# A change to a kernel

A Trainium2 kernel in Tile. Each change is traced through the code before it is run; then its result is given, and at the end why.

## The kernel

This version passes the check below.

~~~python
from contextlib import ExitStack
import concourse.bass as bass
import concourse.tile as tile
from concourse import mybir
from concourse.masks import make_identity
from concourse._compat import with_exitstack
FP = mybir.dt.float32
I32 = mybir.dt.int32
AF = mybir.ActivationFunctionType
ALU = mybir.AluOpType
AX = mybir.AxisListType
PSUM = bass.MemoryType.PSUM
DRAM = bass.MemoryType.DRAM
PE = mybir.EngineType.PE
DVE = mybir.EngineType.DVE
P = 128
LN_EPS = 1e-5
L2_EPS = 1e-12
@with_exitstack
def titans_moe_kernel(
    ctx: ExitStack,
    tc: tile.TileContext,
    x, Wq, Wk, Wv, conv_q, conv_k, conv_v, W_init, ln_gamma, ln_beta, Wg, Wo,
    Wr, br, W1, b1, g1, be1, W2, b2,
    out,
):
    nc = tc.nc
    B, L, D = x.shape
    N = B * L
    H = W_init.shape[1]
    DK = W_init.shape[2]
    E = Wr.shape[1]
    KS = conv_q.shape[1]
    HALO = KS - 1
    BLK = 512
    NB = N // BLK
    BPB = L // BLK
    NC = BLK // P
    NTT = N // P
    HH = H // 2
    NS = (2 * N + E * (P - 1)) // P
    xf = x.rearrange("b l d -> (b l) d")
    of = out.rearrange("b l d -> (b l) d")
    const = ctx.enter_context(tc.tile_pool(name="const", bufs=1))
    keep = ctx.enter_context(tc.tile_pool(name="keep", bufs=1))
    dram = ctx.enter_context(tc.tile_pool(name="dram", bufs=1, space=DRAM))
    xn_d = dram.tile([N, D], FP, name="xn_d")
    slot_d = dram.tile([P * NS, 1], I32, name="slot_d")
    ys_d = dram.tile([P * NS, D], FP, name="ys_d")
    ident = const.tile([P, P], FP, name="ident")
    make_identity(nc, ident)
    nhalf = const.tile([P, P], FP, name="nhalf")
    nc.gpsimd.memset(nhalf, -0.5)
    blk = [keep.tile([P, 2 * BLK], FP, name=f"blk{i}") for i in range(NB)]
    xnT = [t.rearrange("p (a t) -> p a t", a=2) for t in blk]
    res = [t.rearrange("p (c d) -> p c d", c=NC) for t in blk]
    tok = const.tile([P, NTT], I32, name="tok")
    nc.gpsimd.iota(tok, pattern=[[P, NTT]], base=0, channel_multiplier=1)
    addr_i = const.tile([P, 2, NTT], I32, name="addr_i")
    pos_i = const.tile([P, 2, NTT], I32, name="pos_i")
    wts = const.tile([P, 2, NTT], FP, name="wts")
    et_i = const.tile([1, NS], I32, name="et_i")
    g1T = const.tile([P, E, 4], FP, name="g1T")
    with ExitStack() as ph:
        rp = ph.enter_context(tc.tile_pool(name="rt", bufs=1))
        logit = rp.tile([P, NTT, E], FP, name="logit")
        with ExitStack() as ph1:
            lp = ph1.enter_context(tc.tile_pool(name="ln", bufs=3))
            ptr = ph1.enter_context(tc.tile_pool(name="ptr", bufs=4, space=PSUM))
            plg = ph1.enter_context(tc.tile_pool(name="plg", bufs=2, space=PSUM))
            wr = rp.tile([P, 2, E], FP, name="wr")
            nc.scalar.dma_start(out=wr, in_=Wr.rearrange("(a p) e -> p a e", p=P))
            brb = rp.tile([P, E], FP, name="brb")
            nc.scalar.dma_start(out=brb, in_=br.partition_broadcast(P))
            zero_i = rp.tile([P, NS], I32, name="zero_i")
            nc.gpsimd.memset(zero_i, 0)
            nc.scalar.dma_start(
                out=slot_d.rearrange("(p s) o -> p (s o)", p=P), in_=zero_i
            )
            for i in range(NB):
                rows = bass.ts(i, BLK)
                xt = lp.tile([P, NC, D], FP, name="xt")
                nc.sync.dma_start(
                    out=xt, in_=xf[rows, :].rearrange("(c p) d -> p c d", p=P)
                )
                st = lp.tile([P, NC, 6], FP, name="st")
                mv = lp.tile([P, NC, 2], FP, name="mv")
                for c in range(NC):
                    nc.vector.bn_stats(st[:, c, :], xt[:, c, :])
                    nc.vector.bn_aggr(mv[:, c, :], st[:, c, :])
                ve = lp.tile([P, NC], FP, name="ve")
                nc.vector.tensor_scalar(ve, mv[:, :, 1], LN_EPS, None, ALU.add)
                rs = lp.tile([P, NC], FP, name="rs")
                nc.gpsimd.tensor_tensor(rs, ve, nhalf[:, :NC], ALU.pow)
                xn = lp.tile([P, NC, D], FP, name="xn")
                for c in range(NC):
                    nc.vector.tensor_scalar(
                        xn[:, c, :], xt[:, c, :], mv[:, c, 0:1], rs[:, c : c + 1],
                        ALU.subtract, ALU.mult,
                    )
                nc.sync.dma_start(
                    out=xn_d[rows, :].rearrange("(c p) d -> p c d", p=P), in_=xn
                )
                for a in range(2):
                    pt = ptr.tile([P, BLK], FP, name="pt")
                    for c in range(NC):
                        nc.tensor.transpose(
                            pt[:, bass.ts(c, P)], xn[:, c, bass.ts(a, P)], ident
                        )
                    nc.scalar.copy(xnT[i][:, a, :], pt)
                pl = plg.tile([P, NC, E], FP, name="pl")
                for c in range(NC):
                    for a in range(2):
                        nc.tensor.matmul(
                            pl[:, c, :], xnT[i][:, a, bass.ts(c, P)], wr[:, a, :],
                            start=(a == 0), stop=(a == 1),
                        )
                nc.vector.tensor_tensor(
                    logit[:, bass.ts(i, NC), :], pl,
                    brb.unsqueeze(1).to_broadcast([P, NC, E]), ALU.add,
                )
        with ExitStack() as ph2:
            qp = ph2.enter_context(tc.tile_pool(name="rs", bufs=1))
            prt = ph2.enter_context(tc.tile_pool(name="prt", bufs=1, space=PSUM))
            def big(name):
                return qp.tile([P, NTT, E], FP, name=name)
            def small(name):
                return qp.tile([P, NTT], FP, name=name)
            def over_e(t):
                return t.unsqueeze(2).to_broadcast([P, NTT, E])
            iom = qp.tile([P, E], FP, name="iom")
            nc.gpsimd.iota(
                iom, pattern=[[1, E]], base=-E, channel_multiplier=0,
                allow_small_or_imprecise_dtypes=True,
            )
            iomb = iom.unsqueeze(1).to_broadcast([P, NTT, E])
            def first_max(src, name):
                m = small(f"m{name}")
                nc.vector.tensor_reduce(m, src, AX.X, ALU.max)
                t = big("t")
                nc.vector.tensor_tensor(t, src, over_e(m), ALU.is_equal)
                nc.vector.tensor_tensor(t, t, iomb, ALU.mult)
                ix = small(f"ix{name}")
                nc.vector.tensor_reduce(ix, t, AX.X, ALU.min)
                oh = big(f"oh{name}")
                nc.vector.tensor_tensor(oh, iomb, over_e(ix), ALU.is_equal)
                return m, oh
            m1, oh1 = first_max(logit, "1")
            l2 = big("l2")
            nc.vector.scalar_tensor_tensor(l2, oh1, -3.0e38, logit, ALU.mult, ALU.add)
            m2, oh2 = first_max(l2, "2")
            ex = big("t")
            nc.vector.tensor_tensor(ex, logit, over_e(m1), ALU.subtract)
            nc.scalar.activation(ex, ex, AF.Exp)
            e2 = small("e2")
            nc.vector.tensor_tensor(e2, m2, m1, ALU.subtract)
            nc.scalar.activation(e2, e2, AF.Exp)
            sm = small("sm")
            nc.vector.tensor_reduce(sm, ex, AX.X, ALU.add)
            p1 = small("p1")
            nc.vector.reciprocal(p1, sm)
            p2 = small("p2")
            nc.vector.tensor_tensor(p2, e2, p1, ALU.mult)
            den = small("den")
            nc.vector.tensor_tensor(den, p1, p2, ALU.add)
            nc.vector.tensor_scalar(den, den, 1e-9, None, ALU.max)
            rden = small("rden")
            nc.vector.reciprocal(rden, den)
            nc.vector.tensor_tensor(wts[:, 0, :], p1, rden, ALU.mult)
            nc.vector.tensor_tensor(wts[:, 1, :], p2, rden, ALU.mult)
            msk = big("l2")
            nc.vector.tensor_tensor(msk, oh1, oh2, ALU.add)
            ones = qp.tile([P, P], FP, name="ones")
            nc.gpsimd.memset(ones, 1.0)
            tri = qp.tile([P, P], FP, name="tri")
            nc.gpsimd.affine_select(
                out=tri, in_=ones, pattern=[[1, P]], compare_op=ALU.is_gt,
                fill=0.0, base=0, channel_multiplier=-1,
            )
            ppre = prt.tile([P, NTT, E], FP, name="ppre")
            ptot = prt.tile([P, NTT, E], FP, name="ptot")
            hb = NTT // 2
            for w, dst in ((tri, ppre), (ones, ptot)):
                for j in range(2):
                    nc.tensor.matmul(
                        dst[:, bass.ts(j, hb), :], w, msk[:, bass.ts(j, hb), :],
                        start=True, stop=True,
                    )
            tot = big("tot")
            nc.scalar.copy(tot, ptot)
            def scan(src, n, mk):
                cur, s, r = src, 1, 0
                while s < n:
                    nxt = mk(r)
                    nc.vector.tensor_copy(nxt[:, 0:s], cur[:, 0:s])
                    nc.vector.tensor_tensor(
                        nxt[:, s:n], cur[:, s:n], cur[:, 0 : n - s], ALU.add
                    )
                    cur, s, r = nxt, 2 * s, r + 1
                return cur
            inc = scan(tot, NTT, lambda r: big(("sa", "sb")[r % 2]))
            pos = big("pos")
            nc.vector.tensor_tensor(pos, inc, tot, ALU.subtract)
            nc.vector.tensor_tensor(pos, pos, ppre, ALU.add)
            cnt = qp.tile([P, E], FP, name="cnt")
            nc.vector.tensor_copy(cnt, inc[:, NTT - 1, :])
            io64 = qp.tile([P, NTT], FP, name="io64")
            nc.gpsimd.iota(
                io64, pattern=[[P, NTT]], base=0, channel_multiplier=0,
                allow_small_or_imprecise_dtypes=True,
            )
            cmpt = qp.tile([P, E, NTT], FP, name="cmpt")
            nc.vector.tensor_tensor(
                cmpt, cnt.unsqueeze(2).to_broadcast([P, E, NTT]),
                io64.unsqueeze(1).to_broadcast([P, E, NTT]), ALU.is_gt,
            )
            nt = qp.tile([P, E], FP, name="nt")
            nc.vector.tensor_reduce(nt, cmpt, AX.X, ALU.add)
            tend = scan(nt, E, lambda r: qp.tile([P, E], FP, name=f"te{r}"))
            base = qp.tile([P, E], FP, name="base")
            nc.vector.tensor_tensor(base, tend, nt, ALU.subtract)
            nc.vector.tensor_scalar(base, base, float(P), None, ALU.mult)
            nc.vector.tensor_tensor(
                pos, pos, base.unsqueeze(1).to_broadcast([P, NTT, E]), ALU.add
            )
            posf = qp.tile([P, 2, NTT], FP, name="posf")
            for k, oh in enumerate((oh1, oh2)):
                t = big("t")
                nc.vector.tensor_tensor(t, pos, oh, ALU.mult)
                nc.vector.tensor_reduce(posf[:, k, :], t, AX.X, ALU.add)
            nc.vector.tensor_copy(pos_i, posf)
            lo = qp.tile([P, 2, NTT], I32, name="lo")
            nc.vector.tensor_scalar(lo, pos_i, P - 1, None, ALU.bitwise_and)
            hi = qp.tile([P, 2, NTT], I32, name="hi")
            nc.vector.tensor_scalar(hi, pos_i, 7, None, ALU.logical_shift_right)
            nc.vector.scalar_tensor_tensor(
                addr_i, lo, float(NS), hi, ALU.mult, ALU.add
            )
            ios = qp.tile([1, NS], FP, name="ios")
            nc.gpsimd.iota(
                ios, pattern=[[1, NS]], base=0, channel_multiplier=0,
                allow_small_or_imprecise_dtypes=True,
            )
            le = qp.tile([1, NS, E], FP, name="le")
            nc.vector.tensor_tensor(
                le, ios.unsqueeze(2).to_broadcast([1, NS, E]),
                tend[0:1, :].unsqueeze(1).to_broadcast([1, NS, E]), ALU.is_ge,
            )
            et = qp.tile([1, NS], FP, name="et")
            nc.vector.tensor_reduce(et, le, AX.X, ALU.add)
            nc.vector.tensor_scalar(et_i, et, float(E - 1), None, ALU.min)
    with ExitStack() as ph:
        ac = ph.enter_context(tc.tile_pool(name="ac", bufs=1))
        bp = ph.enter_context(tc.tile_pool(name="bp", bufs=2))
        cp = ph.enter_context(tc.tile_pool(name="cp", bufs=2))
        pmm = ph.enter_context(tc.tile_pool(name="pmm", bufs=3, space=PSUM))
        psc = ph.enter_context(tc.tile_pool(name="psc", bufs=1, space=PSUM))
        po = ph.enter_context(tc.tile_pool(name="po", bufs=1, space=PSUM))
        wT = {}
        for n, w in (("k", Wk), ("q", Wq), ("v", Wv), ("g", Wg), ("o", Wo)):
            wl = bp.tile([P, 2, D], FP, name="wl")
            nc.scalar.dma_start(out=wl, in_=w.rearrange("(o p) i -> p o i", p=P))
            pw = pmm.tile([P, BLK], FP, name="mm")
            for a in range(2):
                for o in range(2):
                    nc.tensor.transpose(
                        pw[:, a * D + o * P : a * D + (o + 1) * P],
                        wl[:, o, bass.ts(a, P)], ident,
                    )
            wT[n] = ac.tile([P, 2, D], FP, name=f"w{n}T")
            nc.scalar.copy(wT[n].rearrange("p a o -> p (a o)"), pw)
        cw = {}
        for n, w in (("q", conv_q), ("k", conv_k), ("v", conv_v)):
            cw[n] = ac.tile([P, 2, KS], FP, name=f"c{n}")
            nc.scalar.dma_start(out=cw[n], in_=w.rearrange("(a p) j -> p a j", p=P))
            nc.vector.tensor_scalar(
                cw[n][:, :, KS - 1], cw[n][:, :, KS - 1], 1.0, None, ALU.add
            )
        gb = ac.tile([P, 2], FP, name="gb")
        for j, w in enumerate((ln_gamma, ln_beta)):
            for h in range(HH):
                nc.scalar.dma_start(
                    out=gb[bass.ts(h, DK), j : j + 1], in_=w.rearrange("(d o) -> d o", o=1)
                )
        bd = ac.tile([P, P], FP, name="bd")
        nc.gpsimd.memset(bd, 1.0)
        bd3 = bd.rearrange("p (h d) -> p h d", d=DK)
        nc.gpsimd.affine_select(
            out=bd3, in_=bd3, pattern=[[-DK, HH], [0, DK]], compare_op=ALU.is_ge,
            fill=0.0, base=0, channel_multiplier=1,
        )
        nc.gpsimd.affine_select(
            out=bd3, in_=bd3, pattern=[[DK, HH], [0, DK]], compare_op=ALU.is_ge,
            fill=0.0, base=DK - 1, channel_multiplier=-1,
        )
        hm = ac.tile([P, HH], FP, name="hm")
        nc.vector.tensor_copy(hm, bd3[:, :, 0])
        par = ac.tile([P, 2], FP, name="par")
        hm2 = hm.rearrange("p (r j) -> p j r", j=2)
        nc.vector.tensor_reduce(par, hm2, AX.X, ALU.add)
        cz = ac.tile([P, P], FP, name="cz")
        nc.gpsimd.memset(cz, 1.0)
        nc.gpsimd.affine_select(
            out=cz, in_=cz, pattern=[[1, P]], compare_op=ALU.is_ge,
            fill=0.0, base=0, channel_multiplier=-1,
        )
        czb = cz.unsqueeze(1).to_broadcast([P, 4, P])
        bdb = bd.unsqueeze(1).to_broadcast([P, 2, P])
        s0 = ac.tile([P, 2, P], FP, name="s0")
        nc.gpsimd.memset(s0, 0.0)
        for h in range(H):
            r = (h % HH) * DK
            nc.scalar.dma_start(
                out=s0[r : r + DK, h // HH, r : r + DK], in_=W_init[0, h]
            )
        A = {}
        raw_prev = {}
        def project(i, n):
            a_ = A.setdefault(i, {})
            first = i % BPB == 0
            if n == "g":
                gT = bp.tile([P, 2, BLK], FP, name="gT")
                a_["g"] = gT
            else:
                raw = bp.tile([P, 2, HALO + BLK], FP, name="raw", bufs=4)
                if first:
                    nc.gpsimd.memset(raw[:, :, 0:HALO], 0.0)
                else:
                    nc.gpsimd.tensor_copy(
                        raw[:, :, 0:HALO], raw_prev[n][:, :, BLK : BLK + HALO]
                    )
                raw_prev[n] = raw
                zT = bp.tile([P, 2, BLK], FP, name=f"{n}T")
                a_[n] = zT
                if n == "q":
                    qm = bp.tile([P, 2, 2, BLK], FP, name="qm")
                    a_["qm"] = qm
            for o in range(2):
                pp = pmm.tile([P, BLK], FP, name="mm")
                for a in range(2):
                    nc.tensor.matmul(
                        pp, wT[n][:, a, bass.ts(o, P)], xnT[i][:, a, :],
                        start=(a == 0), stop=(a == 1),
                    )
                if n == "g":
                    nc.scalar.copy(gT[:, o, :], pp)
                    continue
                nc.scalar.copy(raw[:, o, HALO:], pp)
                acc = bp.tile([P, BLK], FP, name="acc")
                nc.scalar.activation(
                    acc, pp, AF.Copy, scale=cw[n][:, o, KS - 1 : KS]
                )
                for j in range(KS - 1):
                    nc.vector.scalar_tensor_tensor(
                        acc, raw[:, o, j : j + BLK], cw[n][:, o, j : j + 1], acc,
                        ALU.mult, ALU.add,
                    )
                nc.scalar.activation(zT[:, o, :], acc, AF.Silu)
                if n == "q":
                    for j in range(2):
                        nc.scalar.activation(
                            qm[:, o, j, :], acc, AF.Silu, scale=par[:, j : j + 1]
                        )
        def norms(i):
            a_ = A[i]
            pn = pmm.tile([P, NC, 2, H], FP, name="mm")
            for z, n in enumerate("qk"):
                sq = bp.tile([P, 2, BLK], FP, name="sq")
                for o in range(2):
                    nc.scalar.activation(sq[:, o, :], a_[n][:, o, :], AF.Square)
                    for c in range(NC):
                        nc.tensor.matmul(
                            pn[:, c, z, bass.ts(o, HH)], sq[:, o, bass.ts(c, P)], hm,
                            start=True, stop=True,
                        )
            ss = bp.tile([P, NC, 2, H], FP, name="ss")
            nc.vector.tensor_scalar(ss, pn, L2_EPS, None, ALU.add)
            rn = bp.tile([P, NC, 2, H], FP, name="rn")
            nc.gpsimd.tensor_tensor(
                rn.rearrange("p c z h -> p (c z h)"),
                ss.rearrange("p c z h -> p (c z h)"),
                nhalf[:, : NC * 2 * H], ALU.pow,
            )
            a_["rn"] = rn
        G = {}
        def heads(t):
            return t.rearrange("p (h d) -> p h d", d=DK)
        def over_d(t):
            return t.unsqueeze(2).to_broadcast([P, H, DK])
        def scores(g):
            i, c = divmod(g, NC)
            a_, cols = A[i], bass.ts(g % NC, P)
            pt = pmm.tile([P, BLK], FP, name="mm")
            for z, n in enumerate("kv"):
                for o in range(2):
                    nc.tensor.transpose(
                        pt[:, z * D + o * P : z * D + (o + 1) * P],
                        a_[n][:, o, cols], ident,
                    )
            kt = cp.tile([P, D], FP, name="kt")
            nc.scalar.copy(kt, pt[:, 0:D])
            vt = cp.tile([P, D], FP, name="vt")
            nc.vector.tensor_tensor(
                heads(vt), heads(pt[:, D : 2 * D]), over_d(a_["rn"][:, c, 1, :]),
                ALU.mult,
            )
            ps = [psc.tile([P, 2, 2, P], FP, name=f"sc{r}") for r in range(4)]
            for o in range(2):
                for r in range(4):
                    rows = bass.ts(r, 32)
                    nc.tensor.matmul(
                        ps[r][:, o], a_["k"][rows, o, cols], a_["qm"][rows, o, :, cols],
                        start=True, stop=True,
                    )
            sm = []
            for r in range(4):
                s = cp.tile([P, 2, 2, P], FP, name=f"sm{r}")
                nc.vector.tensor_tensor(
                    s.rearrange("p o j q -> p (o j) q"),
                    ps[r].rearrange("p o j q -> p (o j) q"), czb, ALU.mult,
                )
                sm.append(s)
            G[g] = {"kt": kt, "vt": vt, "sm": sm}
        state = {}
        def mix(g):
            i, c = divmod(g, NC)
            a_, cols, d_ = A[i], bass.ts(c, P), G[g]
            in_seq = g % (BPB * NC)
            s = s0 if in_seq == 0 else state["s"]
            pso = po.tile([P, D], FP, name="pso")
            for o in range(2):
                nc.tensor.matmul(
                    pso[:, bass.ts(o, P)], a_["q"][:, o, cols], s[:, o, :],
                    start=True, stop=False,
                )
                for h in range(HH):
                    hc = bass.ts(o * HH + h, DK)
                    nc.tensor.matmul(
                        pso[:, hc], d_["sm"][h // 2][:, o, h % 2, :], d_["vt"][:, hc],
                        start=False, stop=(h == HH - 1),
                    )
            if in_seq < BPB * NC - 1:
                pu = pmm.tile([P, 2, P], FP, name="mm")
                for o in range(2):
                    nc.tensor.matmul(
                        pu[:, o, :], d_["kt"][:, bass.ts(o, P)], d_["vt"][:, bass.ts(o, P)],
                        start=True, stop=True,
                    )
                up = cp.tile([P, 2, P], FP, name="up")
                nc.vector.tensor_tensor(up, pu, bdb, ALU.mult)
                s2 = cp.tile([P, 2, P], FP, name="s")
                nc.gpsimd.tensor_tensor(s2, s, up, ALU.add)
                state["s"] = s2
            ot = cp.tile([P, D], FP, name="ot")
            nc.vector.tensor_tensor(
                heads(ot), heads(pso), over_d(a_["rn"][:, c, 0, :]), ALU.mult
            )
            su = cp.tile([P, H], FP, name="su")
            nc.vector.tensor_reduce(su, heads(ot), AX.X, ALU.add)
            oc = cp.tile([P, D], FP, name="oc")
            nc.vector.scalar_tensor_tensor(
                heads(oc), over_d(su), -1.0 / DK, heads(ot), ALU.mult, ALU.add
            )
            sq = cp.tile([P, D], FP, name="osq")
            nc.scalar.activation(sq, oc, AF.Square)
            va = cp.tile([P, H], FP, name="va")
            nc.vector.tensor_reduce(va, heads(sq), AX.X, ALU.add)
            nc.vector.tensor_scalar(va, va, 1.0 / DK, LN_EPS, ALU.mult, ALU.add)
            rs = cp.tile([P, H], FP, name="ors")
            nc.gpsimd.tensor_tensor(rs, va, nhalf[:, :H], ALU.pow)
            on = cp.tile([P, D], FP, name="on")
            nc.vector.tensor_tensor(heads(on), heads(oc), over_d(rs), ALU.mult)
            d_["on"] = on
        def project_out(g):
            i, c = divmod(g, NC)
            a_, cols, d_ = A[i], bass.ts(c, P), G.pop(g)
            pt = pmm.tile([P, 2, P], FP, name="mm")
            for o in range(2):
                nc.tensor.transpose(pt[:, o, :], d_["on"][:, bass.ts(o, P)], ident)
            oT = cp.tile([P, 2, P], FP, name="oT")
            nc.scalar.activation(
                oT, pt, AF.Identity, bias=gb[:, 1:2], scale=gb[:, 0:1]
            )
            og = cp.tile([P, 2, P], FP, name="og")
            nc.vector.tensor_tensor(og, oT, a_["g"][:, :, cols], ALU.mult)
            py = pmm.tile([P, D], FP, name="mm")
            for o in range(2):
                nc.tensor.matmul(
                    py, og[:, o, :], wT["o"][:, o, :], start=(o == 0), stop=(o == 1)
                )
            nc.vector.tensor_tensor(res[i][:, c, :], py, a_["x"][:, c, :], ALU.add)
            if c == NC - 1:
                del A[i]
        def stage(i, part):
            if part == 0:
                project(i, "k")
            elif part == 1:
                project(i, "q")
                norms(i)
            elif part == 2:
                project(i, "v")
            else:
                project(i, "g")
                xr = bp.tile([P, NC, D], FP, name="xr")
                nc.sync.dma_start(
                    out=xr,
                    in_=xf[bass.ts(i, BLK), :].rearrange("(c p) d -> p c d", p=P),
                )
                A[i]["x"] = xr
        for part in range(4):
            stage(0, part)
        for g in range(NTT + 2):
            if g < NTT:
                scores(g)
                for k in range(2):
                    nc.gpsimd.indirect_dma_start(
                        out=slot_d[:, :],
                        out_offset=bass.IndirectOffsetOnAxis(
                            ap=addr_i[:, k, g : g + 1], axis=0
                        ),
                        in_=tok[:, g : g + 1],
                        in_offset=None,
                    )
            if 1 <= g <= NTT:
                mix(g - 1)
            if g >= 2:
                project_out(g - 2)
            if g // NC + 1 < NB:
                stage(g // NC + 1, g % NC)
    with ExitStack() as ph:
        wp = ph.enter_context(tc.tile_pool(name="wp", bufs=1))
        mp = ph.enter_context(tc.tile_pool(name="mp", bufs=3))
        px = ph.enter_context(tc.tile_pool(name="px", bufs=2, space=PSUM))
        phh = ph.enter_context(tc.tile_pool(name="phh", bufs=2, space=PSUM))
        w1 = wp.tile([P, E, 2 * D], FP, name="w1")
        w2 = wp.tile([P, E, 2 * D], FP, name="w2")
        eg = E // 4
        for t, w in ((w1, W1), (w2, W2)):
            for j in range(4):
                es = bass.ts(j, eg)
                eng = nc.sync if j % 2 == 0 else nc.scalar
                eng.dma_start(
                    out=t[:, es, :].rearrange("p e (a o) -> p e a o", a=2),
                    in_=w[es].rearrange("e (a p) o -> p e a o", p=P),
                )
        b1b = wp.tile([P, E, D], FP, name="b1b")
        nc.sync.dma_start(
            out=b1b.rearrange("p e o -> p (e o)"),
            in_=b1.rearrange("e o -> (e o)").partition_broadcast(P),
        )
        b2b = wp.tile([P, E, D], FP, name="b2b")
        nc.scalar.dma_start(
            out=b2b.rearrange("p e o -> p (e o)"),
            in_=b2.rearrange("e o -> (e o)").partition_broadcast(P),
        )
        gl = wp.tile([E, 2, D], FP, name="gl")
        nc.sync.dma_start(out=gl[:, 0, :], in_=g1)
        nc.sync.dma_start(out=gl[:, 1, :], in_=be1)
        pg = px.tile([P, 4, E], FP, name="xT")
        for j in range(2):
            for a in range(2):
                nc.tensor.transpose(
                    pg[:, 2 * j + a, :], gl[:, j, bass.ts(a, P)], ident[:E, :E]
                )
        nc.vector.tensor_copy(g1T.rearrange("p e j -> p j e"), pg)
        slots = wp.tile([P, NS], I32, name="slots")
        nc.sync.dma_start(out=slots, in_=slot_d.rearrange("(p s) o -> p (s o)", p=P))
        M = {}
        def up(t):
            e_pe, e_v = (
                nc.values_load(
                    et_i[0:1, t : t + 1], engines=(eng,), min_val=0, max_val=E - 1,
                    skip_runtime_bounds_check_because="clamped to the experts",
                )
                for eng in (PE, DVE)
            )
            xg = mp.tile([P, D], FP, name="xg", bufs=4)
            nc.gpsimd.indirect_dma_start(
                out=xg[:, :],
                out_offset=None,
                in_=xn_d[:, :],
                in_offset=bass.IndirectOffsetOnAxis(ap=slots[:, t : t + 1], axis=0),
            )
            pt = px.tile([P, 2, P], FP, name="xT")
            for a in range(2):
                nc.tensor.transpose(pt[:, a, :], xg[:, bass.ts(a, P)], ident)
            xT = mp.tile([P, 2, P], FP, name="xTs")
            nc.scalar.copy(xT, pt)
            pu = phh.tile([P, D], FP, name="pu")
            for a in range(2):
                nc.tensor.matmul(
                    pu, xT[:, a, :],
                    w1[:, bass.ds(e_pe, 1), bass.ts(a, D)].rearrange("p e o -> p (e o)"),
                    start=(a == 0), stop=(a == 1),
                )
            hs = mp.tile([P, D], FP, name="hs")
            nc.vector.tensor_tensor(
                hs, pu, b1b[:, bass.ds(e_v, 1), :].rearrange("p e o -> p (e o)"), ALU.add
            )
            st = mp.tile([P, 6], FP, name="hst")
            nc.vector.bn_stats(st, hs)
            mv = mp.tile([P, 2], FP, name="hmv")
            nc.vector.bn_aggr(mv, st)
            ve = mp.tile([P, 1], FP, name="hve")
            nc.vector.tensor_scalar(ve, mv[:, 1:2], LN_EPS, None, ALU.add)
            rs = mp.tile([P, 1], FP, name="hrs")
            nc.gpsimd.tensor_tensor(rs, ve, nhalf[:, 0:1], ALU.pow)
            gt = mp.tile([P, 4], FP, name="gt")
            nc.vector.tensor_copy(
                gt, g1T[:, bass.ds(e_v, 1), :].rearrange("p e j -> p (e j)")
            )
            M[t] = {"hs": hs, "mv": mv, "rs": rs, "gt": gt, "e_pe": e_pe, "e_v": e_v}
        def down(t):
            d_ = M.pop(t)
            hn = mp.tile([P, D], FP, name="hn")
            nc.vector.tensor_scalar(
                hn, d_["hs"], d_["mv"][:, 0:1], d_["rs"], ALU.subtract, ALU.mult
            )
            pt = px.tile([P, 2, P], FP, name="hT")
            for a in range(2):
                nc.tensor.transpose(pt[:, a, :], hn[:, bass.ts(a, P)], ident)
            hT = mp.tile([P, 2, P], FP, name="hTs")
            for a in range(2):
                nc.scalar.activation(
                    hT[:, a, :], pt[:, a, :], AF.Gelu,
                    bias=d_["gt"][:, 2 + a : 3 + a], scale=d_["gt"][:, a : a + 1],
                )
            pd = phh.tile([P, D], FP, name="pd")
            for a in range(2):
                nc.tensor.matmul(
                    pd, hT[:, a, :],
                    w2[:, bass.ds(d_["e_pe"], 1), bass.ts(a, D)].rearrange(
                        "p e o -> p (e o)"
                    ),
                    start=(a == 0), stop=(a == 1),
                )
            ys = mp.tile([P, D], FP, name="ys")
            nc.vector.tensor_tensor(
                ys, pd, b2b[:, bass.ds(d_["e_v"], 1), :].rearrange("p e o -> p (e o)"),
                ALU.add,
            )
            nc.sync.dma_start(out=ys_d[bass.ts(t, P), :], in_=ys)
        for t in range(NS + 1):
            if t < NS:
                up(t)
            if t >= 1:
                down(t - 1)
        for g in range(NTT):
            i, c = divmod(g, NC)
            yk = []
            for k in range(2):
                y = mp.tile([P, D], FP, name=f"y{k}", bufs=4)
                nc.gpsimd.indirect_dma_start(
                    out=y[:, :],
                    out_offset=None,
                    in_=ys_d[:, :],
                    in_offset=bass.IndirectOffsetOnAxis(
                        ap=pos_i[:, k, g : g + 1], axis=0
                    ),
                )
                yk.append(y)
            acc = res[i][:, c, :]
            for k in range(2):
                nc.vector.scalar_tensor_tensor(
                    acc, yk[k], wts[:, k, g : g + 1], acc, ALU.mult, ALU.add
                )
            nc.sync.dma_start(out=of[bass.ts(g, P), :], in_=acc)
_INS = [
    "L0_attn_hidden_states", "L0_attn_Wq", "L0_attn_Wk", "L0_attn_Wv",
    "L0_attn_conv_q", "L0_attn_conv_k", "L0_attn_conv_v", "L0_attn_W_init",
    "L0_attn_ln_gamma", "L0_attn_ln_beta", "L0_attn_Wg", "L0_attn_Wo",
    "L0_ffn_Wr", "L0_ffn_br", "L0_ffn_W1", "L0_ffn_b1", "L0_ffn_g1",
    "L0_ffn_be1", "L0_ffn_W2", "L0_ffn_b2",
]
_OUTS = [((4, 2048, 256), "float32")]
def kernel(**inputs):
    import numpy as _np
    import concourse.bacc as _bacc
    import concourse.tile as _tile
    from concourse import mybir as _mybir
    from concourse.bass_utils import run_bass_kernel_spmd as _run
    nc = _bacc.Bacc("TRN2", target_bir_lowering=False, num_devices=1)
    arrays, args = {}, []
    for name in _INS:
        a = _np.ascontiguousarray(inputs[name])
        arrays[f"in_{name}_dram"] = a
        args.append(nc.dram_tensor(f"in_{name}_dram", a.shape, _mybir.dt.from_np(a.dtype), kind="ExternalInput").ap())
    for i, (shape, dtype) in enumerate(_OUTS):
        dt = _mybir.dt.from_np(_np.dtype(dtype))
        args.append(nc.dram_tensor(f"out_{i}_dram", shape, dt, kind="ExternalOutput").ap())
    with _tile.TileContext(nc) as tc:
        titans_moe_kernel(tc, *args)
    r = _run(nc, [arrays], core_ids=[0])
    got = tuple(r.results[0][f"out_{i}_dram"] for i in range(len(_OUTS)))
    return got[0]
~~~

## The check

Each version is built for the chip and then run in the instruction-level simulator with its race detector on. The run must end, and the outputs must be finite and agree with the reference within bounds. A version can fail by a data race, a semaphore race, a deadlock, NaN or inf, wrong values, a read of memory that it has not written, or a refusal by the build. The simulator fills memory that was never written with NaN and refuses most reads of bytes that still belong to an earlier tile. Tile gives a tile its slot at its first write; tiles of one tag take their slots in the order in which the code first writes them, while other ready work may be reordered; a deadlock over slots is found when the kernel is built.

## Change 1, to the kernel above

~~~diff
--- before.py
+++ after.py
@@ -253,12 +253,13 @@
         ac = ph.enter_context(tc.tile_pool(name="ac", bufs=1))
         bp = ph.enter_context(tc.tile_pool(name="bp", bufs=2))
         cp = ph.enter_context(tc.tile_pool(name="cp", bufs=2))
-        pmm = ph.enter_context(tc.tile_pool(name="pmm", bufs=3, space=PSUM))
+        pmm = ph.enter_context(tc.tile_pool(name="pmm", bufs=2, space=PSUM))
         psc = ph.enter_context(tc.tile_pool(name="psc", bufs=1, space=PSUM))
         po = ph.enter_context(tc.tile_pool(name="po", bufs=1, space=PSUM))
+        psm = ph.enter_context(tc.tile_pool(name="psm", bufs=1, space=PSUM))
         wT = {}
         for n, w in (("k", Wk), ("q", Wq), ("v", Wv), ("g", Wg), ("o", Wo)):
-            wl = bp.tile([P, 2, D], FP, name="wl")
+            wl = bp.tile([P, 2, D], FP, name="wl", tag="acc")
             nc.scalar.dma_start(out=wl, in_=w.rearrange("(o p) i -> p o i", p=P))
             pw = pmm.tile([P, BLK], FP, name="mm")
             for a in range(2):
@@ -298,6 +299,27 @@
         par = ac.tile([P, 2], FP, name="par")
         hm2 = hm.rearrange("p (r j) -> p j r", j=2)
         nc.vector.tensor_reduce(par, hm2, AX.X, ALU.add)
+        cen = ac.tile([P, P], FP, name="cen")
+        nc.vector.scalar_tensor_tensor(cen, bd, -1.0 / DK, ident, ALU.mult, ALU.add)
+        hv = ac.tile([P, 2, 2, 32], FP, name="hv")
+        nc.gpsimd.memset(hv, 0.0)
+        for o in range(2):
+            for z, f in enumerate((1.0 / DK, LN_EPS)):
+                nc.vector.tensor_scalar(
+                    hv[:, z, o, bass.ts(o, HH)], hm, f, None, ALU.mult
+                )
+        ex = ac.tile([P, NC, 2, P], FP, name="ex")
+        exf = ex.rearrange("p c o q -> p (c o q)")
+        nc.gpsimd.memset(exf, 1.0)
+        ex3 = exf.rearrange("p (c h d) -> p c h d", c=NC, d=DK)
+        nc.gpsimd.affine_select(
+            out=ex3, in_=ex3, pattern=[[-32, NC], [-1, H], [0, DK]],
+            compare_op=ALU.is_equal, fill=0.0, base=0, channel_multiplier=1,
+        )
+        tiny = ac.tile([P, 1], FP, name="tiny")
+        nc.gpsimd.memset(tiny, LN_EPS * L2_EPS)
+        tiny2 = ac.tile([P, 1], FP, name="tiny2")
+        nc.gpsimd.memset(tiny2, L2_EPS)
         cz = ac.tile([P, P], FP, name="cz")
         nc.gpsimd.memset(cz, 1.0)
         nc.gpsimd.affine_select(
@@ -313,8 +335,19 @@
             nc.scalar.dma_start(
                 out=s0[r : r + DK, h // HH, r : r + DK], in_=W_init[0, h]
             )
+        s0m = ac.tile([P, 2], FP, name="s0m")
+        nc.vector.tensor_reduce(s0m, s0, AX.X, ALU.add)
+        nc.vector.tensor_scalar(s0m, s0m, -1.0 / DK, None, ALU.mult)
+        for o in range(2):
+            nc.vector.scalar_tensor_tensor(
+                s0[:, o, :], bd, s0m[:, o : o + 1], s0[:, o, :], ALU.mult, ALU.add
+            )
+        NVZ = 3
+        vzs = [ac.tile([P, H * 32], FP, name=f"vz{r}") for r in range(NVZ)]
+        for t in vzs:
+            nc.gpsimd.memset(t, 0.0)
         A = {}
-        raw_prev = {}
+        halo = {n: ac.tile([P, 2, HALO], FP, name=f"h{n}") for n in "kqv"}
         def project(i, n):
             a_ = A.setdefault(i, {})
             first = i % BPB == 0
@@ -322,14 +355,11 @@
                 gT = bp.tile([P, 2, BLK], FP, name="gT")
                 a_["g"] = gT
             else:
-                raw = bp.tile([P, 2, HALO + BLK], FP, name="raw", bufs=4)
+                raw = bp.tile([P, 2, HALO + BLK], FP, name="raw")
                 if first:
                     nc.gpsimd.memset(raw[:, :, 0:HALO], 0.0)
                 else:
-                    nc.gpsimd.tensor_copy(
-                        raw[:, :, 0:HALO], raw_prev[n][:, :, BLK : BLK + HALO]
-                    )
-                raw_prev[n] = raw
+                    nc.gpsimd.tensor_copy(raw[:, :, 0:HALO], halo[n])
                 zT = bp.tile([P, 2, BLK], FP, name=f"{n}T")
                 a_[n] = zT
                 if n == "q":
@@ -356,52 +386,59 @@
                         ALU.mult, ALU.add,
                     )
                 nc.scalar.activation(zT[:, o, :], acc, AF.Silu)
+                if o == 1 and i % BPB < BPB - 1:
+                    nc.gpsimd.tensor_copy(halo[n], raw[:, :, BLK : BLK + HALO])
                 if n == "q":
                     for j in range(2):
                         nc.scalar.activation(
                             qm[:, o, j, :], acc, AF.Silu, scale=par[:, j : j + 1]
                         )
+        def squares(i, n):
+            sq = bp.tile([P, 2, BLK], FP, name=f"sq{n}", bufs=2 if n == "q" else 1)
+            for o in range(2):
+                nc.scalar.activation(sq[:, o, :], A[i][n][:, o, :], AF.Square)
+            return sq
         def norms(i):
             a_ = A[i]
-            pn = pmm.tile([P, NC, 2, H], FP, name="mm")
-            for z, n in enumerate("qk"):
-                sq = bp.tile([P, 2, BLK], FP, name="sq")
-                for o in range(2):
-                    nc.scalar.activation(sq[:, o, :], a_[n][:, o, :], AF.Square)
-                    for c in range(NC):
-                        nc.tensor.matmul(
-                            pn[:, c, z, bass.ts(o, HH)], sq[:, o, bass.ts(c, P)], hm,
-                            start=True, stop=True,
-                        )
-            ss = bp.tile([P, NC, 2, H], FP, name="ss")
-            nc.vector.tensor_scalar(ss, pn, L2_EPS, None, ALU.add)
-            rn = bp.tile([P, NC, 2, H], FP, name="rn")
-            nc.gpsimd.tensor_tensor(
-                rn.rearrange("p c z h -> p (c z h)"),
-                ss.rearrange("p c z h -> p (c z h)"),
-                nhalf[:, : NC * 2 * H], ALU.pow,
-            )
+            a_["sq"] = squares(i, "q")
+            sq = squares(i, "k")
+            pn = psm.tile([P, NC, H], FP, name="sm")
+            for o in range(2):
+                for c in range(NC):
+                    nc.tensor.matmul(
+                        pn[:, c, bass.ts(o, HH)], sq[:, o, bass.ts(c, P)], hm,
+                        start=True, stop=True,
+                    )
+            ss = bp.tile([P, NC, H], FP, name="ss")
+            nc.scalar.activation(ss, pn, AF.Sqrt, bias=tiny2)
+            rn = bp.tile([P, NC, H], FP, name="rn")
+            nc.vector.reciprocal(rn, ss)
             a_["rn"] = rn
         G = {}
         def heads(t):
             return t.rearrange("p (h d) -> p h d", d=DK)
         def over_d(t):
             return t.unsqueeze(2).to_broadcast([P, H, DK])
+        def values(t):
+            return t.rearrange("p (a s d) -> p a s d", s=4, d=DK)[:, :, 0:4:3, :]
         def scores(g):
             i, c = divmod(g, NC)
             a_, cols = A[i], bass.ts(g % NC, P)
             pt = pmm.tile([P, BLK], FP, name="mm")
-            for z, n in enumerate("kv"):
-                for o in range(2):
-                    nc.tensor.transpose(
-                        pt[:, z * D + o * P : z * D + (o + 1) * P],
-                        a_[n][:, o, cols], ident,
-                    )
+            for o in range(2):
+                nc.tensor.transpose(pt[:, bass.ts(o, P)], a_["k"][:, o, cols], ident)
+            for o in range(2):
+                nc.tensor.matmul(
+                    pt[:, D + o * P : D + (o + 1) * P], a_["v"][:, o, cols], cen,
+                    start=True, stop=True,
+                )
             kt = cp.tile([P, D], FP, name="kt")
             nc.scalar.copy(kt, pt[:, 0:D])
-            vt = cp.tile([P, D], FP, name="vt")
+            vz = vzs[g % NVZ]
             nc.vector.tensor_tensor(
-                heads(vt), heads(pt[:, D : 2 * D]), over_d(a_["rn"][:, c, 1, :]),
+                values(vz),
+                pt[:, D : 2 * D].rearrange("p (a s d) -> p a s d", s=2, d=DK),
+                over_d(a_["rn"][:, c, :]).rearrange("p (a s) d -> p a s d", s=2),
                 ALU.mult,
             )
             ps = [psc.tile([P, 2, 2, P], FP, name=f"sc{r}") for r in range(4)]
@@ -420,75 +457,92 @@
                     ps[r].rearrange("p o j q -> p (o j) q"), czb, ALU.mult,
                 )
                 sm.append(s)
-            G[g] = {"kt": kt, "vt": vt, "sm": sm}
+            G[g] = {"kt": kt, "vz": vz, "sm": sm}
         state = {}
         def mix(g):
             i, c = divmod(g, NC)
-            a_, cols, d_ = A[i], bass.ts(c, P), G[g]
+            a_, cols, d_ = A[i], bass.ts(c, P), G.pop(g)
             in_seq = g % (BPB * NC)
             s = s0 if in_seq == 0 else state["s"]
-            pso = po.tile([P, D], FP, name="pso")
+            vz = d_["vz"]
+            if c % 2 == 0:
+                pso = po.tile([P, 2, 2, P], FP, name="pso")
+                a_["pso"] = pso
+            pso = a_["pso"]
             for o in range(2):
                 nc.tensor.matmul(
-                    pso[:, bass.ts(o, P)], a_["q"][:, o, cols], s[:, o, :],
-                    start=True, stop=False,
-                )
-                for h in range(HH):
-                    hc = bass.ts(o * HH + h, DK)
-                    nc.tensor.matmul(
-                        pso[:, hc], d_["sm"][h // 2][:, o, h % 2, :], d_["vt"][:, hc],
-                        start=False, stop=(h == HH - 1),
-                    )
+                    pso[:, o, c % 2, :], s[:, o, :], a_["q"][:, o, cols],
+                    start=True, stop=False, skip_group_check=True,
+                )
+                for j in range(2):
+                    for r in range(4):
+                        h = o * HH + 2 * r + j
+                        nc.tensor.matmul(
+                            pso[bass.ts(r, 32), o, c % 2, :], vz[:, bass.ts(h, 32)],
+                            d_["sm"][r][:, o, j, :],
+                            start=False, stop=(j == 1), skip_group_check=True,
+                        )
             if in_seq < BPB * NC - 1:
-                pu = pmm.tile([P, 2, P], FP, name="mm")
+                pu = psm.tile([P, 2, P], FP, name="sm")
                 for o in range(2):
                     nc.tensor.matmul(
-                        pu[:, o, :], d_["kt"][:, bass.ts(o, P)], d_["vt"][:, bass.ts(o, P)],
-                        start=True, stop=True,
+                        pu[:, o, :], d_["kt"][:, bass.ts(o, P)],
+                        values(vz)[:, bass.ts(o, 4)], start=True, stop=True,
                     )
                 up = cp.tile([P, 2, P], FP, name="up")
                 nc.vector.tensor_tensor(up, pu, bdb, ALU.mult)
                 s2 = cp.tile([P, 2, P], FP, name="s")
                 nc.gpsimd.tensor_tensor(s2, s, up, ALU.add)
                 state["s"] = s2
-            ot = cp.tile([P, D], FP, name="ot")
-            nc.vector.tensor_tensor(
-                heads(ot), heads(pso), over_d(a_["rn"][:, c, 0, :]), ALU.mult
-            )
-            su = cp.tile([P, H], FP, name="su")
-            nc.vector.tensor_reduce(su, heads(ot), AX.X, ALU.add)
-            oc = cp.tile([P, D], FP, name="oc")
-            nc.vector.scalar_tensor_tensor(
-                heads(oc), over_d(su), -1.0 / DK, heads(ot), ALU.mult, ALU.add
-            )
-            sq = cp.tile([P, D], FP, name="osq")
-            nc.scalar.activation(sq, oc, AF.Square)
-            va = cp.tile([P, H], FP, name="va")
-            nc.vector.tensor_reduce(va, heads(sq), AX.X, ALU.add)
-            nc.vector.tensor_scalar(va, va, 1.0 / DK, LN_EPS, ALU.mult, ALU.add)
-            rs = cp.tile([P, H], FP, name="ors")
-            nc.gpsimd.tensor_tensor(rs, va, nhalf[:, :H], ALU.pow)
-            on = cp.tile([P, D], FP, name="on")
-            nc.vector.tensor_tensor(heads(on), heads(oc), over_d(rs), ALU.mult)
-            d_["on"] = on
+            if c == 0:
+                oc = bp.tile([P, 2, BLK], FP, name="oc", bufs=1)
+                osq = bp.tile([P, 2, BLK], FP, name="osq", bufs=1)
+                a_["oc"], a_["osq"] = oc, osq
+            if c % 2 == 1:
+                to = slice((c - 1) * P, (c + 1) * P)
+                src = pso.rearrange("p o c q -> p o (c q)")
+                nc.scalar.copy(a_["oc"][:, :, to], src)
+                nc.scalar.activation(a_["osq"][:, :, to], src, AF.Square)
+        def norm_out(i):
+            a_ = A[i]
+            pv = psm.tile([P, P], FP, name="sm")
+            for z, t in enumerate((a_["osq"], a_["sq"])):
+                for o in range(2):
+                    for c in range(NC):
+                        nc.tensor.matmul(
+                            pv[bass.ts(c, 32), :], hv[:, z, o, :], t[:, o, bass.ts(c, P)],
+                            start=(z == 0 and o == 0), stop=(z == 1 and o == 1),
+                            skip_group_check=True,
+                        )
+            sd = bp.tile([P, P], FP, name="sd")
+            nc.scalar.activation(sd, pv, AF.Sqrt, bias=tiny)
+            rs = bp.tile([P, P], FP, name="ors")
+            nc.vector.reciprocal(rs, sd)
+            og = bp.tile([P, 2, BLK], FP, name="og", bufs=1)
+            for o in range(2):
+                pb = pmm.tile([P, BLK], FP, name="mm")
+                for c in range(NC):
+                    nc.tensor.matmul(
+                        pb[:, bass.ts(c, P)], ex[:, c, o, :], rs, start=True, stop=True
+                    )
+                on = bp.tile([P, BLK], FP, name="on")
+                nc.vector.tensor_tensor(on, a_["oc"][:, o, :], pb, ALU.mult)
+                nc.scalar.activation(
+                    on, on, AF.Identity, bias=gb[:, 1:2], scale=gb[:, 0:1]
+                )
+                nc.gpsimd.tensor_tensor(og[:, o, :], on, a_["g"][:, o, :], ALU.mult)
+            a_["og"] = og
         def project_out(g):
             i, c = divmod(g, NC)
-            a_, cols, d_ = A[i], bass.ts(c, P), G.pop(g)
-            pt = pmm.tile([P, 2, P], FP, name="mm")
-            for o in range(2):
-                nc.tensor.transpose(pt[:, o, :], d_["on"][:, bass.ts(o, P)], ident)
-            oT = cp.tile([P, 2, P], FP, name="oT")
-            nc.scalar.activation(
-                oT, pt, AF.Identity, bias=gb[:, 1:2], scale=gb[:, 0:1]
-            )
-            og = cp.tile([P, 2, P], FP, name="og")
-            nc.vector.tensor_tensor(og, oT, a_["g"][:, :, cols], ALU.mult)
+            a_, cols = A[i], bass.ts(c, P)
+            xr = cp.tile([P, D], FP, name="xr")
+            nc.sync.dma_start(out=xr, in_=xf[bass.ts(g, P), :])
             py = pmm.tile([P, D], FP, name="mm")
             for o in range(2):
                 nc.tensor.matmul(
-                    py, og[:, o, :], wT["o"][:, o, :], start=(o == 0), stop=(o == 1)
-                )
-            nc.vector.tensor_tensor(res[i][:, c, :], py, a_["x"][:, c, :], ALU.add)
+                    py, a_["og"][:, o, cols], wT["o"][:, o, :], start=(o == 0), stop=(o == 1)
+                )
+            nc.vector.tensor_tensor(res[i][:, c, :], py, xr, ALU.add)
             if c == NC - 1:
                 del A[i]
         def stage(i, part):
@@ -501,12 +555,6 @@
                 project(i, "v")
             else:
                 project(i, "g")
-                xr = bp.tile([P, NC, D], FP, name="xr")
-                nc.sync.dma_start(
-                    out=xr,
-                    in_=xf[bass.ts(i, BLK), :].rearrange("(c p) d -> p c d", p=P),
-                )
-                A[i]["x"] = xr
         for part in range(4):
             stage(0, part)
         for g in range(NTT + 2):
@@ -523,8 +571,10 @@
                     )
             if 1 <= g <= NTT:
                 mix(g - 1)
-            if g >= 2:
-                project_out(g - 2)
+            if g >= NC and g % NC == 0:
+                norm_out(g // NC - 1)
+                for c in range(NC):
+                    project_out(g - NC + c)
             if g // NC + 1 < NB:
                 stage(g // NC + 1, g % NC)
     with ExitStack() as ph:
~~~

### Trace

1. Hunks in order.
- Pools: `pmm` goes from 3 to 2 bufs, new PSUM pool `psm` (1 buf, tag `sm`); `wl` joins tag `acc`.
- New constants `cen`, `hv`, `ex`, `tiny`, `tiny2`.
- `s0` rows are centred; three zeroed `vz` tiles; `halo` tiles replace `raw_prev`.
- `raw` drops to 2 bufs; the halo is saved after `o == 1`.
- `squares`/`norms`: `sqq` (2 bufs) is kept, `sqk` has 1 buf, `pn` sits in `psm`, Sqrt plus reciprocal.
- `scores`: v is centred by a matmul with `cen` and written into `values(vz)`.
- `mix`: transposed `pso` shared by two chunks, `pu` in `psm`, `oc`/`osq` with 1 buf.
- New `norm_out` (`pv`, `pb`, `og`); `project_out` loads `xr` per chunk.
- The loop calls `norm_out` and four `project_out` when `g % NC == 0`.

2. Shapes. N = 8192, NB = 16, BPB = 4, NC = 4, NTT = 64. `bd3` needs HH·DK = 128, and `sm[h // 2]` has four entries, so HH = 8, H = 16, DK = 16. `vz` is [128, 512].

3. PSUM banks: `pmm` 2, `psc` 4, `po` 1 (`pso` 2·2·128 fp32 = 2 KiB), `psm` 1. The total is 8, which fits.

4. SBUF per partition, in KiB.
- `keep` 64; `const` about 3.5.
- `ac`: weights 10, `ex` 4, `vz` 6, `s0` 1, `cen`/`hv`/`bd`/`cz` 2, small tiles about 0.5, giving 23.5.
- `bp`: `acc` 4 (`wl` is also 2 KiB), `gT` 8, `raw` about 8.1, `kT`/`qT`/`vT` 24, `qm` 16, `sqq` 8, `sqk` 4, `ss`/`rn` 1, `oc`/`osq`/`og` 12, `sd`/`ors` 2, `on` 4, giving 91.1.
- `cp`: `kt` 2, `sm0..3` 16, `up` 2, `s` 2, `xr` 2, giving 24.
- The sum is about 206, within 5 KiB of the roughly 208 KiB given by the Trainium skill page "SBUF — State Buffer".

In bytes, with 32-byte padding and KS taken as 4 (KS and E are not printed):
- `keep` 65536.
- `const`: 512 + 512 + 256 + 3·512, `et_i` about 576, `g1T` 256 for E = 16, total 3648.
- `ac`: 10240 + 4096 + 6144 + 1024 + 2048, plus 12 small tiles of 32 = 384, total 23936.
- `bp`: 4096 + 8192 + 2·4128 + 24576 + 16384 + 8192 + 4096 + 1024 + 12288 + 2048 + 4096 = 93248.
- `cp` 24576.
- Total 210944 against about 212,800, so about 1,900 bytes remain. The margin is thin but positive.

5. Slot lifetimes against program order.
- Does `gT` wait on a later reader? gT(i+1) is written at g = 4i+3. It reuses the slot of gT(i−1), last read in `norm_out(i−1)` at g = 4i.
- sqq(i+1) is written at g = 4i+1, and its predecessor sqq(i−1) was also read at g = 4i.
- oc(i) is first written in `mix(4i+1)` at g = 4i+2. oc(i−1) was released by `norm_out` at g = 4i. `mix(4i+3)` runs before `norm_out(i)` within g = 4i+4.
- qT(i+1) at g = 4i+1 needs qT(i−1), last read by `mix(4i−1)` at g = 4i.
- The `psm` tiles are `pu`, `pv` and `pn`, each consumed directly after its writes. `pmm` tiles are likewise consumed at once.
- At g = 64, `mix(63)`, `norm_out(15)` and `project_out(60..63)` run; g = 65 does nothing.

Every release precedes the next allocation in code order, so no slot cycle forms.

6. Halo. `halo[n]` is written for `i % BPB < 3`, after both halves of `raw` are filled, and read only when `i % BPB != 0`. Block 1 reads block 0's copy, block 4 takes the memset, and block 3 writes nothing. Every read has its writer.

7. `vz` layout. `values` selects s = 0 and 3 of each 64-column group a. Head 2a lands at columns 64a..64a+15 and head 2a+1 at 64a+48..64a+63. The slice `ts(h, 32)` is therefore [v, 0] for even h and [0, v] for odd h. With h = 8o + 2r + j the output partitions are 32r + 16j + d, the local head's rows. The zero parts come from the memset and are never rewritten. `values(vz)[:, ts(o, 4)]` gives heads 8o..8o+7 as a 3-D moving operand of 128 columns. vz(g) is read in `mix(g)` at iteration g+1 and rewritten at g+3.

8. `pso` accumulation. Does one group clear another's bits? The Trainium skill page "PSUM — Partial Sum Buffer" states that a first matmul clears the written-bits, not the data, of the bank over the quadrants it writes, and that matmuls run in program order. For each o, the `start=True` matmul covers all 128 partitions and sets its 128 columns; eight accumulations follow before the next start. Finished regions keep their data until the copy at odd c. Reads of `pso` come after the last write of the pair.

9. `pv` accumulation. At z = 0, o = 0, each c starts its own quadrant `ts(c, 32)`, and quadrants are independent. The later three matmuls per quadrant add. Row 32c + 8o + h gets Σoc²/16 + eps·|q|². Rows 16..31 of each quadrant get 0, since `hv` is memset to zero. `tiny` = 1e-17 gives sd ≈ 3e-9 and a finite reciprocal near 3e8, which `ex` multiplies by 0, so no NaN arises.

10. `ex` select. The predicate is p − 32c − h == 0 with h in 0..15 over (o, q): flat column o·128 + q gives h = 8o + q // 16. `pb[q, token]` picks row 32c + 8o + q // 16, matching step 9. All 128 rows of `rs` are written.

11. Algebra. The old path normalised o·rq with rq = (|q|² + L2_EPS)^−½. Centring and dividing gives oc / sqrt(var + eps·(|q|² + L2_EPS)), which is `pv + tiny`. Centring is linear over dv: v is centred by `cen` = I − bd/16 (symmetric), and scaling by rk per head commutes with it. `s0` rows hold one nonzero block, so `s0m` is the negated block mean and `bd` confines it. The operand swap gives out[dv, q] = s[dk, dv]ᵀ·qT and vzᵀ·sm[key, q], the transpose of the old result. `gb` is per partition (h, d) as before.

12. Operand legality. GpSimd touches no PSUM (`on`, `gT`, `og` and `halo`, for example, are in SBUF). Each VectorE op has at most one PSUM tensor input, and SBUF input pairs start at partition 0. Matmul outputs at partitions 0/32/64/96 with 32 columns match the tile-position rule of the Trainium skill page "TensorE: Matmul & The Clock Gate". Column tiles may share a bank; all use full rows. `res[i]` aliases `xnT[i]`, whose last read is at g = 4i−1, before the writes at g = 4i+4.

13. Weighing. No certain fault was found. The remaining risks are a build refusal, from the SBUF margin of about 2 KiB, or a fault in the partition-sliced accumulation groups, which carry `skip_group_check=True`. The riskiest new access is the quadrant accumulation into `pv`, opened by `start=(z == 0 and o == 0)` issued once per quadrant. The forecast is a pass, with H the next most likely.

Verdict before the run: it passes the check (chance of passing: 66 in 100).

### Result

The version deadlocked.

~~~text
DeadlockException: Deadlock detected!
Tile hv_1101 (needed by I-1197, InstTensorCopy from kernel.py::390) is waiting for a slot of tag 'hv' (without tag= or offset=, a tile's tag is its name) of pool 'ac' (bufs=1); all of that tag's slots are held by hv_1054.
Tile sm0_1808 (needed by I-1809, InstTensorTensor from kernel.py::455) is waiting for a slot of tag 'sm0' (without tag= or offset=, a tile's tag is its name) of pool 'cp' (bufs=2); all of that tag's slots are held by sm0_1549, sm0_1698.
Tile sm1_1810 (needed by I-1811, InstTensorTensor from kernel.py::455) is waiting for a slot of tag 'sm1' (without tag= or offset=, a tile's tag is its name) of pool 'cp' (bufs=2); all of that tag's slots are held by sm1_1551, sm1_1700.
Tile sc0_1881 (needed by I-1885, InstMatmult from kernel.py::448) is waiting for a slot of tag 'sc0' (without tag= or offset=, a tile's tag is its name) of pool 'psc' (bufs=1); all of that tag's slots are held by sc0_1796.
Tile sc1_1882 (needed by I-1886, InstMatmult from kernel.py::448) is waiting for a slot of tag 'sc1' (without tag= or offset=, a tile's tag is its name) of pool 'psc' (bufs=1); all of that tag's slots are held by sc1_1797.
Tile sc2_1883 (needed by I-1887, InstMatmult from kernel.py::448) is waiting for a slot of tag 'sc2' (without tag= or offset=, a tile's tag is its name) of pool 'psc' (bufs=1); all of that tag's slots are held by sc2_1798.
Tile sc3_1884 (needed by I-1888, InstMatmult from kernel.py::448) is waiting for a slot of tag 'sc3' (without tag= or offset=, a tile's tag is its name) of pool 'psc' (bufs=1); all of that tag's slots are held by sc3_1799.
Tile sm2_1812 (needed by I-1813, InstTensorTensor from kernel.py::455) is waiting for a slot of tag 'sm2' (without tag= or offset=, a tile's tag is its name) of pool 'cp' (bufs=2); all of that tag's slots are held by sm2_1553, sm2_1702.
[cut]
~~~

## Trying a fix

The message says that hv_1101, needed by I-1197, waits for tag 'hv' of pool 'ac' (bufs=1), held by hv_1054. Two live tiles bear that name: `hv = ac.tile([P, 2, 2, 32], FP, name="hv")`, and the entry that `name=f"h{n}"` makes for n = "v". The first is read in every `norm_out`, so block 0's halo copy cannot take its slot. Block 1's v then lacks its halo, so `vz` of chunk 4 and `mix(4)` likely cannot run, which leaves the listed sm and sc tiles held. The message is cut; no other tag is inferred. The halo line set it off. A repair can give both tiles slots for the whole loop. Renaming the halo family removes the collision; two bufs would duplicate the larger constant. The other printed `ac` names are distinct.

~~~diff
--- before.py
+++ after.py
@@ -348,5 +348,5 @@
             nc.gpsimd.memset(t, 0.0)
         A = {}
-        halo = {n: ac.tile([P, 2, HALO], FP, name=f"h{n}") for n in "kqv"}
+        halo = {n: ac.tile([P, 2, HALO], FP, name=f"halo{n}") for n in "kqv"}
         def project(i, n):
             a_ = A.setdefault(i, {})
~~~

The halo copies get tags `halok`, `haloq` and `halov`, so block 0's v copy no longer waits for the constant, and the later blocks can follow. One more 32-byte slot is taken; step 4 already counted it, and its total leaves about 2 KiB. The printed slot order shows no second cycle. The remaining risks are a fault after scheduling, in the quadrant accumulation or the numbers, that the deadlock hid. A pass is likelier. Chance of passing: 82 in 100.

The patched version passed the check.

The run confirms that the shared tag was the fault and that no second deadlock lay behind it. The patch cures the fault for the check: `halov` takes a slot beside the constant's. It adds no wait, undoes no part of the change and gives up one small slot. Renaming the constant would have done as well. The left-out lines stay unread, and the patched version was not run on a chip.

## Why change 1 failed

The deciding rule is in the message: without `tag=` or `offset=`, a tile's tag is its name, and in pool `ac`, opened with `bufs=1`, a tag has one slot. A tile that is still to be read keeps that slot, whatever the purpose of the tile that wants it. The kernel before the change had neither tile: it carried the halo through `raw_prev`, that is, in the `raw` tiles of pool `bp`.

On a chip. The build stops while the instructions are being ordered, so no program exists and nothing reaches a chip.

The trace in hindsight. Step 5 went wrong: "Every release precedes the next allocation in code order, so no slot cycle forms." It followed some tags of `bp` and of PSUM and left out those of `ac`. Step 6 followed `halo[n]` to "Every read has its writer" without expanding `name=f"h{n}"` over `"kqv"`. Doing so gives the name of the constant that step 1 had listed and on which step 9 relied. Both lines are printed in the diff.

Step 4 counted twelve small `ac` tiles, the v halo among them, and the constant apart. Two separate slots are what the patched version has; in the failing version the two tiles share one, so under its own assumptions the total of step 4 is 32 bytes too high for that version. The SBUF and accumulation-group risks ranked in step 13 did not stop the patched version. The forecast of a pass in step 13 was false, because it rested on the conclusion of step 5.

To carry over. When a change adds tiles to a pool, expand every generated name such as `f"h{n}"` over its loop values and compare the resulting tags with the pool's other tags. Where a tag has one slot, of two tiles of that tag whose lifetimes overlap, the second waits for the first one's slot; if the first one's last reader depends on the second, the build deadlocks.
